# Two graph-attention layers followed by a shared-and-routed mixture-of-experts feed-forward

A Trainium2 kernel in raw Bass, and a series of changes to it. Each change is traced through the code, then its result is given.

The kernel takes the B = 4 graphs as two pairs; each pass of a `Fori` loop carries a pair through two attention layers, so there are SLOTS = 4 graph-layers of UNITS = 4 units of work per pass. The tensor queue computes features, scores, transposes and weighted sums into PSUM, the scalar queue copies and exponentiates, and the vector queue masks, normalises and applies the gates. After attention, the two shared experts run in PIECES = 10 column pieces per graph, and `down` accumulates their output in `ps_pt` for `save_base` to read. The gpsimd queue scatters the router's rows to DRAM slots, and a later loop runs the routed experts tile by tile and adds their rows into `out`. All order between engines comes from counted semaphores, many of whose waits carry the offset FREE = 1.

## The inputs

The reference program's inputs, by name, type and shape:

~~~text
x: float32 [4, 256, 256]
ctx_512: float32 [4, 256, 64]
g_xattn: float32 [1]
g_ffn: float32 [1]
L0_xattn_W0: float32 [8, 64, 32]
L0_xattn_a_self0: float32 [8, 32]
L0_xattn_a_neigh0: float32 [8, 32]
L0_xattn_b0: float32 [8, 32]
L0_xattn_W1: float32 [8, 256, 32]
L0_xattn_a_self1: float32 [8, 32]
L0_xattn_a_neigh1: float32 [8, 32]
L0_xattn_b1: float32 [8, 32]
L0_ffn_w_router: float32 [8, 256]
L0_ffn_wg: float32 [8, 640, 256]
L0_ffn_wu: float32 [8, 640, 256]
L0_ffn_wd: float32 [8, 256, 640]
L0_ffn_sg: float32 [2, 640, 256]
L0_ffn_su: float32 [2, 640, 256]
L0_ffn_sd: float32 [2, 256, 640]
~~~

## The kernel

This version passes the check below. Parts that the changes do not touch are left out, as marked.

~~~python
from contextlib import ExitStack
import concourse.bass as bass
from concourse import mybir
F32 = mybir.dt.float32
BF16 = mybir.dt.bfloat16
U32 = mybir.dt.uint32
I32 = mybir.dt.int32
ALU = mybir.AluOpType
ACT = mybir.ActivationFunctionType
AX = mybir.AxisListType
P = 128
B, N, D = 4, 256, 256
F_IN = 64
HEADS, FO = 8, 32
E, NSH, I = 8, 2, 640
T = B * N
HV = N // P
TT = T // P
KC = D // P
IC = I // P
TOPK = 2
SLOT_TILES = TOPK * TT + E - 1
REGION = T + P
REGIONS = E + 1
ROW = D + 8
W_COL, ID_COL = D, D + 1
QUAD = 4
UNITS = HV * HEADS // QUAD
LAYERS = 2
LEAK = 0.2
MASK = 1e10
EPS = 1e-5
BIG = 3.0e38
GU = 2 * I
W_EXP = KC * GU + IC * D
GATE_CHUNKS = ((0, 256), (256, 256), (512, 128))
PARTS = 3
SIDES = 2
PART_ROWS = 32 * PARTS
RAMPS = 12
PIECES = NSH * IC
SLOTS_IN = 6
PEELED = 4
ROUTED_LOOPS = (SLOT_TILES - 1 - PEELED) // SLOTS_IN
N_PARAMS = 2 * LAYERS * D + LAYERS * D + 2
FREE = 1
PAIR = 2
PAIRS = B // PAIR
SLOTS = PAIR * LAYERS
ALL_UNITS = SLOTS * UNITS
AHEAD = 3
DSTEP_PAIR = 90
def gate_col(i):
    c0, cw = GATE_CHUNKS[i * P // 256]
    return 2 * c0 + i * P - c0, 2 * c0 + cw + i * P - c0
def build(nc, x, ctx_t, w0, w1, params, w_router, w_experts, slots, out):
    with ExitStack() as stack:
        def sb(name, shape, dt=F32):
            return stack.enter_context(nc.sbuf_tensor(name, shape, dt))[(slice(None),) * len(shape)]
        def bank(name, shape, dt=F32):
            return stack.enter_context(nc.psum_tensor(name, shape, dt))[(slice(None),) * len(shape)]
        def sem(name):
            return stack.enter_context(nc.semaphore(name))
        weights = sb("weights", [P, (E + NSH) * W_EXP])
        rows = [[sb(f"rows{c}{k}", [P, HV, ROW]) for k in range(TOPK)] for c in range(PAIR)]
        x_norm_t = [sb(f"x_norm_t{c}", [P, KC, N]) for c in range(PAIR)]
# ... lines 67 to 70 left out
        tanh_gates = sb("tanh_gates", [P, 2])
        hidden = sb("hidden", [P, NSH * IC * N])
        hid_shared = hidden.rearrange("p (e i n) -> p e i n", e=NSH, i=IC)
        hid = hidden[:, 0:2 * I].rearrange("p (s i) -> p s i", s=2)
        hid_t = hidden[:, 2 * I:4 * I].rearrange("p (s i n) -> p s i n", s=2, i=IC)
        gate_tanh = sb("gate_tanh", [P, 3, N])
        gate_silu = sb("gate_silu", [P, 3, N])
        y_sb = sb("y_sb", [P, HV, D])
        tile_in = sb("tile_in", [P, SLOTS_IN, ROW])
        tile_t = sb("tile_t", [P, 2, KC, P])
        w1_sb = sb("w1_sb", [P, KC, D])
        wa_sb = sb("wa_sb", [P, 1 + KC, PART_ROWS])
        LATE = 4
        scratch_at = [(E - LATE) * W_EXP]
        def carve(shape, dt=F32):
# ... lines 86 to 91 left out
            assert scratch_at[0] <= E * W_EXP
            v = weights[:, a:a + n]
            if dt != F32:
                v = v.bitcast(dt)
            if len(shape) == 3:
                v = v.rearrange("p (a b) -> p a b", a=shape[1])
            return v
        x_in = [carve([P, HV, D]) for c in range(PAIR)]
        mask = [carve([P, HV, D]) for c in range(PAIR)]
        ctx_sb = [carve([P, N]) for c in range(PAIR)]
        w0_sb = carve([P, D])
        params_sb = carve([P, N_PARAMS])
        pick_self = carve([P, HEADS, N], BF16)
        pick_neigh = carve([P, HEADS, P], BF16)
        feat = [carve([P, HV, D]) for c in range(PAIR)]
        parts_t = [carve([P, N], BF16) for c in range(PAIR)]
        rest = carve([P, N])
        logits = carve([P, AHEAD, QUAD * N])
        probs_t = carve([P, 2, QUAD * HV * P])
        neg_max = carve([P, AHEAD, QUAD])
        sums = carve([P, PAIR, HV * HEADS])
        o_inv = carve([P, HV * HEADS])
        stats = [carve([P, HV, 8]) for c in range(PAIR)]
        att = carve([P, HV, D])
        elu = [carve([P, HV, D]) for c in range(PAIR)]
        h0_t = [carve([P, KC, N]) for c in range(PAIR)]
        wa_prod = logits
        a_of = params_sb[:, 0:2 * LAYERS * D].rearrange("p (l s h f) -> p l s h f", l=LAYERS, s=SIDES, h=HEADS)
        bias_of = params_sb[:, 2 * LAYERS * D:3 * LAYERS * D].rearrange("p (l d) -> p l d", l=LAYERS)
        gates = params_sb[:, 3 * LAYERS * D:3 * LAYERS * D + 2]
        ps_z = bank("ps_z", [P, 2, 512])
        ps_pt = bank("ps_pt", [P, QUAD * HV * P])
        ps_y = ps_pt.rearrange("p (h c d) -> p h c d", h=HV, c=PAIR)
        ps_f = bank("ps_f", [P, 512])
        ps_t = bank("ps_t", [P, 512])
        ps_o = bank("ps_o", [P, 512])
        ps_gu = bank("ps_gu", [P, 512])
        ps_chunk = (ps_z[:, 0, :], ps_z[:, 1, :], ps_gu)
        ld_w, ld_w1, ld_params = sem("ld_w"), sem("ld_w1"), sem("ld_params")
        ld_x = [sem(f"ld_x{c}") for c in range(PAIR)]
        ld_ctx = [sem(f"ld_ctx{c}") for c in range(PAIR)]
        ld_shared = sem("ld_shared")
        ld_expert = [sem(f"ld_expert{e}") for e in range(E)]
        const_step, ident_ready = sem("const_step"), sem("ident_ready")
        pick_ready, ramp_ready = sem("pick_ready"), sem("ramp_ready")
        gates_ready, wa_step, wa_ready = sem("gates_ready"), sem("wa_step"), sem("wa_ready")
        dstep, bn_ready, var_ready, inv_ready, mask_ready = sem("dstep"), sem("bn_ready"), sem("var_ready"), sem("inv_ready"), sem("mask_ready")
        dve_passed, pool_passed = sem("dve_passed"), sem("pool_passed")
        node_scores, feat_ready, feat_copied, parts_ready = sem("node_scores"), sem("feat_ready"), sem("feat_copied"), sem("parts_ready")
        z_ready, z_copied, bent_ready, max_ready = sem("z_ready"), sem("z_copied"), sem("bent_ready"), sem("max_ready")
        probs_ready, probs_turned, probs_copied = sem("probs_ready"), sem("probs_turned"), sem("probs_copied")
        o_ready, o_read, att_ready, exp_ready = sem("o_ready"), sem("o_read"), sem("att_ready"), sem("exp_ready")
        h0_ready, h0_turned, h0_copied = sem("h0_ready"), sem("h0_turned"), sem("h0_copied")
        x_norm_ready, x_norm_turned, x_norm_copied = sem("x_norm_ready"), sem("x_norm_turned"), sem("x_norm_copied")
        rows_copied, router_ready, router_exped = sem("rows_copied"), sem("router_ready"), sem("router_exped")
        both_ready, ranks_ready, sent_ready, st_rows, rows_sent = sem("both_ready"), sem("ranks_ready"), sem("sent_ready"), sem("st_rows"), sem("rows_sent")
        gu_ready, tanh_ready, silu_ready, hid_ready = sem("gu_ready"), sem("tanh_ready"), sem("silu_ready"), sem("hid_ready")
        y_ready, y_saved, st_base = sem("y_ready"), sem("y_saved"), sem("st_base")
        fill_step, st_fill, table_ready = sem("fill_step"), sem("st_fill"), sem("table_ready")
        r_gu, r_tanh, r_silu, r_hid = sem("r_gu"), sem("r_tanh"), sem("r_silu"), sem("r_hid")
        r_ht, r_htc, r_y, r_ysb = sem("r_ht"), sem("r_htc"), sem("r_y"), sem("r_ysb")
        r_ld = [sem(f"r_ld{i}") for i in range(SLOTS_IN)]
        r_xt, r_xtc, r_add = sem("r_xt"), sem("r_xtc"), sem("r_add")
        w_exp = weights.rearrange("p (e w) -> p e w", e=E + NSH)
        router_exp = sb("router_exp", [P, HV, E])
        score_r = sb("score_r", [P, HV, E])
# ... lines 158 to 186 left out
        def _(sp):
            def load_graph(n, c):
                sp.dma_start(ctx_sb[c][0:F_IN, :], ctx_t[n]).then_inc(ld_ctx[c], 16)
                sp.dma_start(x_in[c], x[n * N:(n + 1) * N, :].rearrange("(h p) d -> p h d", p=P)).then_inc(ld_x[c], 16)
            sp.dma_start(params_sb, params.rearrange("(o d) -> o d", o=1).to_broadcast([P, N_PARAMS])).then_inc(ld_params, 16)
            for n in range(PAIR):
                load_graph(n, n)
            sp.dma_start(w_exp[:, E:E + NSH, :], w_experts[E:E + NSH].rearrange("e p w -> p e w")).then_inc(ld_shared, 16)
            sp.wait_ge(fill_step, 3)
            fill = pad_row.rearrange("p (o r) -> p o r", o=1).to_broadcast([P, REGION // P, ROW])
# ... lines 197 to 209 left out
            def load_tile(j, slot):
                row = sp.value_load(row_i[0:1, bass.ds(j, 1)], min_val=0, max_val=REGION * REGIONS - P)
                sp.dma_start(tile_in[:, slot, :], slots[bass.ds(row, P), :]).then_inc(r_ld[slot], 16)
            for j in range(SLOTS_IN):
                load_tile(j, j)
            FULL = SLOT_TILES // SLOTS_IN - 1
# ... lines 216 to 225 left out
        def _(pool):
# ... lines 227 to 234 left out
            for part in range(PARTS):
                if part > 0:
                    pool.wait_ge(pick_ready, SIDES * part)
                for side in range(SIDES):
                    v = pick8[:, side, :]
                    pool.affine_select(out=v, in_=v, compare_op=ALU.not_equal, fill=1.0,
                                       base=-(32 * part + side * HEADS), pattern=[[-1, HEADS]],
                                       channel_multiplier=1).then_inc(pick_ready, 1)
            pool.memset(ones_bf, 1.0).then_inc(ramp_ready, 1)
            pool.memset(below, 1.0).then_inc(const_step, 1)
# ... lines 245 to 247 left out
            for ramp, step, first, mult in ((ramp_pri, -1, E, 0), (ramp_128, P, 0, 0), (ramp_tile, 1, 0, 0),
                                            (ramp_region, REGION, 0, 0), (next_row, REGION, 0, 0), (token_id, P, 0, 1)):
                pool.iota(ramp, pattern=[[step, ramp.shape[1]]], base=first, channel_multiplier=mult,
                          allow_small_or_imprecise_dtypes=True).then_inc(ramp_ready, 1)
            pool.memset(zero_row, 0.0).then_inc(fill_step, 1)
            pool.memset(pad_row, 0.0).then_inc(fill_step, 1)
# ... lines 254 to 259 left out
            def power(nth, c):
                pool.wait_ge(var_ready, nth + 1)
                pool.tensor_tensor(stats[c][:, :, 7:8], stats[c][:, :, 7:8], minus_half.rearrange("p (a o) -> p a o", o=1),
                                   ALU.pow).then_inc(inv_ready, 1)
            def copy_rows(n, c):
                pool.wait_ge(x_norm_ready, HV * n + HV)
                pool.sem_inc(pool_passed, 1)
                pool.tensor_copy(rows[c][1][:, :, 0:D], rows[c][0][:, :, 0:D]).then_inc(rows_copied, 1)
            def send_rows(n, c):
                pool.wait_ge(sent_ready, n + 1)
                pool.sem_inc(pool_passed, 1)
                for k in range(TOPK):
                    for half in range(HV):
                        pool.indirect_dma_start(
                            out=slots, out_offset=bass.IndirectOffsetOnAxis(ap=pos[:, c, k, half:half + 1], axis=0),
                            in_=rows[c][k][:, half, :], in_offset=None).then_inc(st_rows, 16)
            with pool.Fori(0, PAIRS) as p:
                for c in range(PAIR):
# ... lines 278 to 285 left out
                pool.sem_inc(rows_sent, 1)
            pool.wait_ge(st_base, 16 * (B + FREE))
            def add_tile(j, slot, y_slot):
                pool.wait_ge(r_ysb, j + 1)
                pool.sem_inc(pool_passed, 1)
                pool.indirect_dma_start(
                    out=out, out_offset=bass.IndirectOffsetOnAxis(ap=tile_in[:, slot, ID_COL:ID_COL + 1].bitcast(U32), axis=0),
                    in_=y_sb[:, y_slot, :], in_offset=None, compute_op=ALU.add).then_inc(r_add, 16)
                pool.wait_ge(r_add, 16 * (j + 1))
            with pool.Fori(0, SLOT_TILES // SLOTS_IN) as q:
# ... lines 296 to 300 left out
        def _(pe):
            def features(p, l):
                c = l % PAIR
                if l < PAIR:
                    pe.wait_ge(ld_ctx[c], 16 * (p + 1))
                    src = [(ctx_sb[c][0:F_IN, :], w0_sb[0:F_IN, :], wa_sb[0:F_IN, 0, :])]
                else:
                    pe.wait_ge(h0_copied, PAIR * p + c + 1)
                    src = [(h0_t[c][:, k, :], w1_sb[:, k, :], wa_sb[:, 1 + k, :]) for k in range(KC)]
                for k, (v, w, wa) in enumerate(src):
                    mm = pe.matmul(ps_t[0:PART_ROWS, 0:N], wa, v, start=(k == 0), stop=(k == len(src) - 1))
                mm.then_inc(node_scores, 1)
                for half in range(HV):
                    for k, (v, w, wa) in enumerate(src):
                        mm = pe.matmul(ps_f[:, half * D:(half + 1) * D], v[:, half * P:(half + 1) * P], w,
                                       start=(k == 0), stop=(k == len(src) - 1))
                mm.then_inc(feat_ready, 1)
            def scores(p, w):
                l, u = w // UNITS, w % UNITS
                half, quad = u // 2, u % 2
                v = parts_t[l % PAIR]
                if u == 0:
                    pe.wait_ge(parts_ready, SLOTS * p + l + 1)
                pe.wait_ge(z_copied, ALL_UNITS * p + w + FREE)
                for pair in range(QUAD // 2):
                    h = quad * QUAD + 2 * pair
                    pe.matmul(ps_z[:, pair, :], v[0:PART_ROWS, half * P:(half + 1) * P],
                              pick_self[0:PART_ROWS, h:h + 2, :], start=True, stop=False, skip_group_check=True)
                    for i in range(2):
                        mm = pe.matmul(ps_z[:, pair, i * N:(i + 1) * N], pick_neigh[0:PART_ROWS, h + i, :],
                                       v[0:PART_ROWS, :], start=False, stop=True, skip_group_check=True)
                mm.then_inc(z_ready, 1)
            def turn(p, w):
                n = ALL_UNITS * p + w
                pe.wait_ge(probs_ready, n + 1)
                pe.wait_ge(probs_copied, n + FREE)
                for i in range(QUAD * HV):
                    mm = pe.transpose(ps_pt[:, i * P:(i + 1) * P], logits[:, w % AHEAD, i * P:(i + 1) * P], ident)
                mm.then_inc(probs_turned, 1)
            def weigh(p, w):
                l, u = w // UNITS, w % UNITS
                half, quad = u // 2, u % 2
                if u == 0:
                    pe.wait_ge(feat_copied, SLOTS * p + l + 1)
                    pe.wait_ge(o_read, SLOTS * p + l + FREE)
                pe.wait_ge(probs_copied, ALL_UNITS * p + w + 1 + FREE)
                for i in range(QUAD):
                    h = quad * QUAD + i
                    for m in range(HV):
                        mm = pe.matmul(ps_o[:, half * D + h * FO:half * D + (h + 1) * FO],
                                       probs_t[:, w % 2, (i * HV + m) * P:(i * HV + m + 1) * P],
                                       feat[l % PAIR][:, m, h * FO:(h + 1) * FO],
                                       start=(m == 0), stop=(m == HV - 1))
                if u == UNITS - 1:
                    mm.then_inc(o_ready, 1)
            def turn_rows(src, done):
                for half in range(HV):
                    for k in range(KC):
                        mm = pe.transpose(ps_t[:, (k * HV + half) * P:(k * HV + half + 1) * P],
                                          src[:, half, k * P:(k + 1) * P], ident)
                mm.then_inc(done, 1)
            def turn_x_norm(p, c):
                pe.wait_ge(x_norm_ready, HV * (PAIR * p + c + 1))
                turn_rows(rows[c][0], x_norm_turned)
            def router(p, c):
                pe.wait_ge(x_norm_copied, PAIR * p + c + 1)
                if c > 0:
                    pe.wait_ge(router_exped, PAIR * p + c)
                for half in range(HV):
                    for k in range(KC):
                        mm = pe.matmul(ps_f[:, half * E:(half + 1) * E], x_norm_t[c][:, k, half * P:(half + 1) * P],
                                       router_w[:, k, :], start=(k == 0), stop=(k == KC - 1))
                mm.then_inc(router_ready, 1)
            def ranks(p, c):
                pe.wait_ge(both_ready, PAIR * p + c + 1)
                if c == 0:
                    pe.wait_ge(o_read, SLOTS * (p + 1) + FREE)
                first, second = both_bf[:, 0:E], both_bf[:, E:2 * E]
                pe.matmul(ps_o[:, 0:E], below, first, start=True, stop=True)
                pe.matmul(ps_o[:, E:2 * E], below, second, start=True, stop=False)
                pe.matmul(ps_o[:, E:2 * E], ones_bf, first, start=False, stop=True)
                pe.matmul(ps_o[:, 2 * E:3 * E], ones_bf, first, start=True, stop=False)
                pe.matmul(ps_o[:, 2 * E:3 * E], ones_bf, second, start=False, stop=True).then_inc(ranks_ready, 1)
            def gate_up(p, c, i):
                m = PIECES * c + i
                if m >= 3:
                    pe.wait_ge(hid_ready, PAIR * PIECES * p + m - 2)
                base = (E + i // IC) * W_EXP
                for part, col in enumerate(gate_col(i % IC)):
                    for k in range(KC):
                        a = base + k * GU + col
                        mm = pe.matmul(ps_chunk[m % 3][:, part * N:(part + 1) * N], weights[:, a:a + P],
                                       x_norm_t[c][:, k, :], start=(k == 0), stop=(k == KC - 1))
                mm.then_inc(gu_ready, 1)
            def down(p, c, e):
                pe.wait_ge(hid_ready, PIECES * (PAIR * p + c) + IC * (e + 1))
                if c > 0 and e == 0:
                    pe.wait_ge(y_saved, PAIR * p + c)
                for half in range(HV):
                    for i in range(IC):
                        a = (E + e) * W_EXP + KC * GU + i * D
                        mm = pe.matmul(ps_y[:, half, c, :], hid_shared[:, e, i, half * P:(half + 1) * P], weights[:, a:a + D],
                                       start=(e == 0 and i == 0), stop=(e == NSH - 1 and i == IC - 1))
                if e == NSH - 1:
                    mm.then_inc(y_ready, 1)
            pe.wait_ge(ident_ready, 1)
            pe.wait_ge(ld_w, 32)
            pe.wait_ge(ld_w1, 16)
            pe.wait_ge(wa_ready, 1)
            with pe.Fori(0, PAIRS) as p:
                features(p, 0)
                scores(p, 0)
                scores(p, 1)
                for w in range(ALL_UNITS):
                    l, u = w // UNITS, w % UNITS
                    if u == 2 and l < SLOTS - 1:
                        if l >= 1:
                            pe.wait_ge(h0_ready, PAIR * p + l)
                            turn_rows(elu[l - 1], h0_turned)
                        turn(p, w)
                        features(p, l + 1)
                        weigh(p, w - 1)
                        scores(p, w + 2)
                    else:
                        if w + 2 < ALL_UNITS:
                            scores(p, w + 2)
                        turn(p, w)
                        if w > 0:
                            weigh(p, w - 1)
                turn_x_norm(p, 0)
                weigh(p, ALL_UNITS - 1)
                router(p, 0)
                pe.wait_ge(ld_shared, 16)
                for c in range(PAIR):
                    for i in range(PIECES):
                        gate_up(p, c, i)
                        if i == 6:
                            ranks(p, c)
                    if c == 0:
                        turn_x_norm(p, 1)
                    down(p, c, 0)
                    if c == 0:
                        router(p, 1)
                    down(p, c, 1)
                pe.wait_ge(router_exped, PAIR * (p + 1))
                pe.wait_ge(sent_ready, PAIR * (p + 1))
                pe.wait_ge(y_saved, PAIR * (p + 1))
            for e in range(E):
                pe.wait_ge(ld_expert[e], 16)
            def turn_in(q, r):
                j = SLOTS_IN * q + r
                pe.wait_ge(r_ld[r % SLOTS_IN], 16 * (q + r // SLOTS_IN + 1))
                if not isinstance(j, int) or j >= 1:
                    pe.wait_ge(r_xtc, j)
                for k in range(KC):
                    mm = pe.transpose(ps_t[:, k * P:(k + 1) * P], tile_in[:, r % SLOTS_IN, k * P:(k + 1) * P], ident)
                mm.then_inc(r_xt, 1)
            def gate_chunk(q, r, c, off):
                j = SLOTS_IN * q + r
                c0, cw = GATE_CHUNKS[c]
                if c == 0:
                    pe.wait_ge(r_xtc, j + 1)
                if not isinstance(j, int) or j >= 1:
                    pe.wait_ge(r_hid, 3 * j + c - 2)
                for k in range(KC):
                    mm = pe.matmul(ps_chunk[c][:, 0:2 * cw], tile_t[:, r % 2, k, :],
                                   weights[:, bass.ds(off + (k * GU + 2 * c0), 2 * cw)],
                                   start=(k == 0), stop=(k == KC - 1))
                mm.then_inc(r_gu, 1)
            def expert_at(q, r):
                e = pe.value_load(expert_i[0:1, bass.ds(SLOTS_IN * q + r, 1)], min_val=0, max_val=E - 1)
                return e * W_EXP
            def turn_hidden(q, r):
                j = SLOTS_IN * q + r
                pe.wait_ge(r_hid, 3 * j + 3)
                if not isinstance(j, int) or j >= 1:
                    pe.wait_ge(r_htc, j)
                for i in range(IC):
                    mm = pe.transpose(ps_pt[:, i * P:(i + 1) * P], hid[:, r % 2, i * P:(i + 1) * P], ident)
                mm.then_inc(r_ht, 1)
            def down_tile(q, r):
                j = SLOTS_IN * q + r
                off = expert_at(q, r)
                pe.wait_ge(r_htc, j + 1)
                if not isinstance(j, int) or j >= 1:
                    pe.wait_ge(r_ysb, j)
                for i in range(IC):
                    mm = pe.matmul(ps_o[:, 0:D], hid_t[:, r % 2, i, :],
                                   weights[:, bass.ds(off + (KC * GU + i * D), D)], start=(i == 0), stop=(i == IC - 1))
                mm.then_inc(r_y, 1)
            def step(q, r):
                s = SLOTS_IN * q + r
# ... lines 493 to 515 left out
        def _(act):
# ... lines 517 to 519 left out
            act.dma_start(w0_sb[0:F_IN, :], w0).then_inc(ld_w, 16)
            act.dma_start(w1_sb, w1.rearrange("(k p) n -> p k n", p=P)).then_inc(ld_w1, 16)
            act.dma_start(router_w, w_router.rearrange("(k p) e -> p k e", p=P)).then_inc(ld_w, 16)
            act.wait_ge(ld_params, 16)
            act.activation(tanh_gates, gates, ACT.Tanh).then_inc(gates_ready, 1)
            def copy_features(p, l):
                act.wait_ge(feat_ready, SLOTS * p + l + 1)
                act.activation(feat[l % PAIR].rearrange("p a d -> p (a d)"), ps_f, ACT.Copy).then_inc(feat_copied, 1)
            def copy_scores(p, w):
                act.wait_ge(z_ready, ALL_UNITS * p + w + 1)
                act.activation(logits[:, w % AHEAD, :], ps_z.rearrange("p a n -> p (a n)"), ACT.Copy).then_inc(z_copied, 1)
            def exponent(p, w):
                l, u = w // UNITS, w % UNITS
                act.wait_ge(max_ready, ALL_UNITS * p + w + 1)
                for i in range(QUAD):
                    v = logits[:, w % AHEAD, i * N:(i + 1) * N]
                    s = u * QUAD + i
                    ins = act.activation(v, v, ACT.Exp, bias=neg_max[:, w % AHEAD, i:i + 1], scale=-1.0,
                                         accum_out=sums[:, l % PAIR, s:s + 1])
                ins.then_inc(probs_ready, 1)
            def copy_turned(p, w):
                act.wait_ge(probs_turned, ALL_UNITS * p + w + 1)
                act.activation(probs_t[:, w % 2, :], ps_pt, ACT.Copy).then_inc(probs_copied, 1)
            def elu_exponent(p, l):
                act.wait_ge(att_ready, SLOTS * p + l + 1)
                act.activation(att_exp, att, ACT.Exp).then_inc(exp_ready, 1)
            def copy_h0(p, c):
                act.wait_ge(h0_turned, PAIR * p + c + 1)
                act.activation(h0_t[c].rearrange("p k n -> p (k n)"), ps_t, ACT.Copy).then_inc(h0_copied, 1)
            def copy_x_norm(p, c):
                act.wait_ge(x_norm_turned, PAIR * p + c + 1)
                act.activation(x_norm_t[c].rearrange("p k n -> p (k n)"), ps_t, ACT.Copy).then_inc(x_norm_copied, 1)
            def router_exponent(p, c):
                n = PAIR * p + c
                act.wait_ge(router_ready, n + 1)
                if c > 0:
                    act.wait_ge(both_ready, n)
                act.activation(router_exp, ps_f[:, 0:HV * E].rearrange("p (a e) -> p a e", a=HV), ACT.Exp, scale=-1.0).then_inc(router_exped, 1)
            def tanh_piece(p, c, i):
                s = (PIECES * c + i) % 3
                act.wait_ge(gu_ready, PIECES * (PAIR * p + c) + i + 1)
                act.activation(gate_tanh[:, s, :], ps_chunk[s][:, 0:N], ACT.Tanh, scale=0.5).then_inc(tanh_ready, 1)
            with act.Fori(0, PAIRS) as p:
# ... lines 563 to 584 left out
                for c in range(PAIR):
# ... lines 586 to 590 left out
                    n = PAIR * p + c
                    act.wait_ge(y_saved, n + 1)
                    act.dma_start(out[bass.ds(n * N, N), :].rearrange("(h p) d -> p h d", p=P), y_sb).then_inc(st_base, 16)
            def copy_in(q, r):
                act.wait_ge(r_xt, SLOTS_IN * q + r + 1)
                act.activation(tile_t[:, r % 2, :, :].rearrange("p a b -> p (a b)"), ps_t[:, 0:D], ACT.Copy).then_inc(r_xtc, 1)
# ... lines 597 to 618 left out
        def _(dve):
# ... lines 620 to 622 left out
            def link(ins):
                count[0] += 1
                ins.then_inc(dstep, 1)
                dve.wait_ge(dstep, base[0] + count[0])
            dve.wait_ge(ld_params, 16)
            dve.wait_ge(ld_w, 32)
            dve.wait_ge(ld_w1, 16)
            dve.wait_ge(const_step, 4)
            n_wa = 0
# ... lines 632 to 644 left out
            ins.then_inc(wa_ready, 1)
            dve.wait_ge(pick_ready, SIDES * PARTS)
            dve.tensor_copy(pick_self, pick8[:, 0, :].rearrange("p (h o) -> p h o", o=1).to_broadcast([P, HEADS, N]))
            dve.tensor_copy(pick_neigh, pick8[:, 1, :].rearrange("p (h o) -> p h o", o=1).to_broadcast([P, HEADS, P]))
            def normalise(src, c, nth):
                for half in range(HV):
                    dve.bn_stats(stats[c][:, half, 0:6], src[:, half, :]).then_inc(bn_ready, 1)
                dve.wait_ge(bn_ready, HV * (nth + 1))
                dve.sem_inc(dve_passed, 1)
                for half in range(HV):
                    ins = dve.bn_aggr(stats[c][:, half, 6:8], stats[c][:, half, 0:6])
                link(ins)
                dve.tensor_scalar(stats[c][:, :, 7:8], stats[c][:, :, 7:8], EPS, None, ALU.add).then_inc(var_ready, 1)
                dve.wait_ge(inv_ready, nth + 1)
            def make_mask(p, c):
                dve.wait_ge(ld_x[c], 16 * (p + 1))
                normalise(x_in[c], c, 2 * PAIR * p + c)
                for half in range(HV):
                    ins = dve.tensor_scalar(mask[c][:, half, :], x_in[c][:, half, :], stats[c][:, half, 6:7], stats[c][:, half, 7:8],
                                            ALU.subtract, ALU.mult)
                link(ins)
                dve.tensor_scalar(mask[c], mask[c], 1.0, MASK, ALU.subtract, ALU.mult).then_inc(mask_ready, 1)
            def split_scores(p, l):
                dve.wait_ge(node_scores, SLOTS * p + l + 1)
                v, z = parts_t[l % PAIR], ps_t[0:PART_ROWS, 0:N]
                link(dve.tensor_copy(v[0:PART_ROWS, :], z))
                link(dve.tensor_tensor(rest[0:PART_ROWS, :], z, v[0:PART_ROWS, :], ALU.subtract))
                link(dve.tensor_copy(v[0:64, :], rest[0:64, :]))
                dve.tensor_tensor(v[0:32, :], rest[0:32, :], v[0:32, :], ALU.subtract).then_inc(parts_ready, 1)
            def mask_max(p, w):
                l, u = w // UNITS, w % UNITS
                n = ALL_UNITS * p + w
                if w in (0, UNITS):
                    dve.wait_ge(mask_ready, PAIR * p + l + 1)
                dve.wait_ge(z_copied, n + 1 + FREE)
                z = logits[:, w % AHEAD, :]
                dve.scalar_tensor_tensor(out=z, in0=z, scalar=LEAK, in1=z, op0=ALU.mult, op1=ALU.max).then_inc(bent_ready, 1)
# ... lines 682 to 688 left out
            def finish(p, l):
# ... lines 690 to 692 left out
                dve.tensor_tensor(att.rearrange("p a (h f) -> p (a h) f", h=HEADS), ps_o.rearrange("p (h f) -> p h f", f=FO),
                                  o_inv.rearrange("p (h o) -> p h o", o=1).to_broadcast([P, HV * HEADS, FO]), ALU.mult
                                  ).then_inc(o_read, 1)
                dve.wait_ge(o_read, n + 1 + FREE)
                dve.tensor_tensor(att, att, bias_of[:, l // PAIR, :].rearrange("p (o d) -> p o d", o=1).to_broadcast([P, HV, D]),
                                  ALU.add).then_inc(att_ready, 1)
                dve.wait_ge(att_ready, n + 1)
                link(dve.tensor_scalar(elu[c], att, 0.0, -1.0, ALU.max, ALU.add))
                dve.wait_ge(exp_ready, n + 1)
                ins = dve.scalar_tensor_tensor(out=elu[c], in0=att_exp, scalar=1.0, in1=elu[c], op0=ALU.min, op1=ALU.add)
                if l < PAIR:
                    ins.then_inc(h0_ready, 1)
                else:
                    link(ins)
            def after_attention(p, c):
                n = PAIR * p + c
                link(dve.scalar_tensor_tensor(out=x1[c], in0=elu[c], scalar=tanh_gates[:, 0:1], in1=x_in[c],
                                              op0=ALU.mult, op1=ALU.add))
                normalise(x1[c], c, 2 * PAIR * p + PAIR + c)
                dve.wait_ge(rows_sent, p + FREE)
                for half in range(HV):
                    dve.tensor_scalar(rows[c][0][:, half, 0:D], x1[c][:, half, :], stats[c][:, half, 6:7], stats[c][:, half, 7:8],
                                      ALU.subtract, ALU.mult).then_inc(x_norm_ready, 1)
            def silu_up(n, ready_tanh, ready_silu, ready_hid, s, w, gate, up, dst):
                dve.wait_ge(ready_tanh, n + 1)
                dve.scalar_tensor_tensor(out=gate_silu[:, s, 0:w], in0=gate_tanh[:, s, 0:w], scalar=1.0, in1=gate,
                                         op0=ALU.add, op1=ALU.mult).then_inc(ready_silu, 1)
                dve.wait_ge(ready_silu, n + 1)
                dve.scalar_tensor_tensor(out=dst, in0=gate_silu[:, s, 0:w], scalar=0.5, in1=up,
                                         op0=ALU.mult, op1=ALU.mult).then_inc(ready_hid, 1)
            def shared_piece(p, c, i):
                s = (PIECES * c + i) % 3
                silu_up(PIECES * (PAIR * p + c) + i, tanh_ready, silu_ready, hid_ready, s, N, ps_chunk[s][:, 0:N],
                        ps_chunk[s][:, N:2 * N], hid_shared[:, i // IC, i % IC, :])
            def save_base(p, c):
                n = PAIR * p + c
                dve.wait_ge(y_ready, n + 1)
                dve.wait_ge(st_base, 16 * (n + FREE))
                dve.scalar_tensor_tensor(out=y_sb, in0=ps_y[:, :, c, :],
                                         scalar=tanh_gates[:, 1:2], in1=x1[c], op0=ALU.mult, op1=ALU.add).then_inc(y_saved, 1)
            def over_experts(ap):
                return ap.rearrange("p (t o) -> p t o", o=1).to_broadcast([P, HV, E])
            def over_tiles(ap, n=HV):
                return ap.rearrange("p (o e) -> p o e", o=1).to_broadcast([P, n, E])
            def te(ap):
                return ap.rearrange("p (t e) -> p t e", e=E)
            def choose(p, c):
                dve.wait_ge(router_exped, PAIR * p + c + 1)
                link(dve.tensor_scalar(score_r, router_exp, 1.0, None, ALU.add))
                link(dve.reciprocal(score_r, score_r))
                for k in range(TOPK):
                    link(dve.tensor_reduce(best[:, k, :], score_r, AX.X, ALU.max))
                    link(dve.tensor_tensor(te(tmp_r), score_r, over_experts(best[:, k, :]), ALU.is_equal))
                    link(dve.tensor_tensor(te(tmp_r), te(tmp_r), over_tiles(ramp_pri), ALU.mult))
                    link(dve.tensor_reduce(top_r, te(tmp_r), AX.X, ALU.max))
                    link(dve.tensor_tensor(te(sel[:, k, :]), te(tmp_r), over_experts(top_r), ALU.is_equal))
                    if k == 0:
                        link(dve.scalar_tensor_tensor(out=score_r, in0=te(sel[:, 0, :]), scalar=-4.0, in1=score_r,
                                                      op0=ALU.mult, op1=ALU.add))
                dve.tensor_tensor(both_bf, sel[:, 0, :], sel[:, 1, :], ALU.add).then_inc(both_ready, 1)
            def place(p, c):
                link(dve.tensor_tensor(top_r, best[:, 0, :], best[:, 1, :], ALU.add))
                link(dve.reciprocal(top_r, top_r))
                dve.wait_ge(ranks_ready, PAIR * p + c + 1)
                link(dve.tensor_tensor(te(before), te(ps_o[:, 0:HV * E]), over_tiles(next_row), ALU.add))
                link(dve.tensor_tensor(next_row, next_row, ps_o[:, HV * E:(HV + 1) * E], ALU.add))
                dve.wait_ge(rows_copied, PAIR * p + c + 1)
                for k in range(TOPK):
                    link(dve.tensor_tensor(best[:, k, :], best[:, k, :], top_r, ALU.mult))
# ... lines 762 to 793 left out
            with dve.Fori(0, PAIRS) as p:
# ... lines 795 to 825 left out
                assert count[0] == DSTEP_PAIR, count[0]
            dve.wait_ge(st_base, 16 * (B + FREE))
            def hidden_chunk(q, r, c):
                c0, cw = GATE_CHUNKS[c]
                silu_up(3 * (SLOTS_IN * q + r) + c, r_tanh, r_silu, r_hid, c, cw, ps_chunk[c][:, 0:cw],
                        ps_chunk[c][:, cw:2 * cw], hid[:, r % 2, c0:c0 + cw])
            def scale_output(q, r):
                j = SLOTS_IN * q + r
                dve.wait_ge(r_y, j + 1)
                if not isinstance(j, int) or j >= 2:
                    dve.wait_ge(r_add, 16 * (j - 1))
                dve.tensor_scalar(y_sb[:, r % 2, :], ps_o[:, 0:D], tile_in[:, r % SLOTS_IN, W_COL:W_COL + 1], None, ALU.mult
                                  ).then_inc(r_ysb, 1)
            def step(q, r):
                s = SLOTS_IN * q + r
                inner = not isinstance(s, int)
                if inner or s < SLOT_TILES:
                    hidden_chunk(q, r, 0)
                if inner or s >= 2:
                    scale_output(q, r - 2)
                if inner or s < SLOT_TILES:
                    hidden_chunk(q, r, 1)
                    hidden_chunk(q, r, 2)
# ... lines 849 to 855 left out
def kernel(x, ctx_512, g_xattn, g_ffn, L0_xattn_W0, L0_xattn_a_self0, L0_xattn_a_neigh0, L0_xattn_b0,
# ... lines 857 to 861 left out
    from concourse.bass_utils import run_bass_kernel_spmd
    def expert_rows(gate, up, down):
        n = gate.shape[0]
        g = np.asarray(gate).transpose(0, 2, 1).reshape(n, KC, P, I)
        u = np.asarray(up).transpose(0, 2, 1).reshape(n, KC, P, I)
        cols = []
        for c0, cw in GATE_CHUNKS:
            cols += [g[..., c0:c0 + cw], u[..., c0:c0 + cw]]
        gu = np.concatenate(cols, -1).transpose(0, 2, 1, 3).reshape(n, P, KC * GU)
        d = np.asarray(down).transpose(0, 2, 1).reshape(n, IC, P, D).transpose(0, 2, 1, 3).reshape(n, P, IC * D)
        return np.concatenate([gu, d], -1)
# ... lines 873 to 886 left out
    args = {n: nc.dram_tensor(n, a.shape, mybir.dt.from_np(a.dtype), kind="ExternalInput").ap()
            for n, a in arrays.items()}
    args["slots"] = nc.dram_tensor("slots", (REGIONS * REGION, ROW), mybir.dt.float32, kind="Internal").ap()
    args["out"] = nc.dram_tensor("out", (T + P, D), mybir.dt.float32, kind="ExternalOutput").ap()
# ... lines 891 to 894 left out
~~~

## The check

Each version is built for the chip and then run in the instruction-level simulator with its race detector on. The run must end, and the outputs must be finite and agree with the reference within bounds. A version can fail by a data race (a PSUM bank conflict among them), a semaphore race, a deadlock, NaN or inf, wrong values, a read of memory that it has not written, or a refusal by the build. The simulator fills memory that was never written with NaN and refuses most reads of bytes that still belong to an earlier tile.

## Change 1, to the kernel above

~~~diff
--- before.py
+++ after.py
@@ -383,6 +383,10 @@
                 pe.matmul(ps_o[:, 2 * E:3 * E], ones_bf, second, start=False, stop=True).then_inc(ranks_ready, 1)
             def gate_up(p, c, i):
                 m = PIECES * c + i
+                if m == 0:
+                    pe.wait_ge(x_norm_copied, PAIR * p + 1)
+                if m == 1:
+                    pe.wait_ge(z_copied, ALL_UNITS * (p + 1) + FREE)
                 if m >= 3:
                     pe.wait_ge(hid_ready, PAIR * PIECES * p + m - 2)
                 base = (E + i // IC) * W_EXP
@@ -405,11 +409,12 @@
                     mm.then_inc(y_ready, 1)
             pe.wait_ge(ident_ready, 1)
             pe.wait_ge(ld_w, 32)
-            pe.wait_ge(ld_w1, 16)
             pe.wait_ge(wa_ready, 1)
+            pe.wait_ge(pick_ready, 2)
             with pe.Fori(0, PAIRS) as p:
                 features(p, 0)
                 scores(p, 0)
+                features(p, 1)
                 scores(p, 1)
                 for w in range(ALL_UNITS):
                     l, u = w // UNITS, w % UNITS
~~~

The change adds x_norm_copied and z_copied waits to gate_up, swaps the pe queue's ld_w1 wait for a pick_ready one, and adds a features(p, 1) call between scores(p, 0) and scores(p, 1). Two things are to be checked: whether ps_f has been read by copy_features(p, 0) before features(p, 1) writes it, and whether node_scores and feat_ready rise exactly SLOTS times per pass.

`copy_features(p, 0)` on the act queue reads all 512 columns of `ps_f` after `feat_ready` and then raises `feat_copied`, which the pe queue awaits in `weigh`. Between `features(p, 0)` and the new `features(p, 1)` stands `scores(p, 0)`. Its `parts_ready` comes from `split_scores`, which `node_scores` releases, and `features` raises `node_scores` before its `ps_f` matmuls. Its `z_copied` wait is for 1 at p = 0; `copy_scores(p, 0)` needs the `z_ready` that `scores(p, 0)` raises after that wait, so the 1 was there earlier. `ld_ctx[1]` counts a load.

None of these waits follows the copy's read. The tensor engine can therefore write `ps_f` while the scalar engine reads it. `ps_f` is one bank, and the PSUM page of the Trainium skill makes simultaneous access by two engines to one bank and quadrant a collision.

For the counts, the loop still calls `features(p, l + 1)` at u == 2 for l = 0, 1, 2. With `features(p, 0)` and the added call that is five increments per pass against SLOTS = 4. This second fault is met later, because the `ps_f` conflict arises in the first pass before the loop over w.

Verdict: it fails with a data race.

Result: the version failed with a data race.

~~~text
PsumBankConflict: PSUM bank conflict (core 0): PE WRITE(ps_f) and the earlier Activation READ(ps_f) both use PSUM bank 4, partitions 0-31, and nothing orders them: the earlier instruction is Activation instruction #5 and engine PE is only synchronized with Activation instructions through #4. Two engines may not access one 2048-byte PSUM bank within the same 32-partition quadrant at the same time, reads included and whether or not their bytes overlap (here partitions 0-127 on Activation and 0-127 on PE): the bank is one single-ported RAM per partition and the hardware does not arbitrate. On trn2 the NEFF runs to completion and NRT reports TRAINIUM_NC_ERROR_TYPE_PSUM_COLLISION (NRT_EXEC_COMPLETED_WITH_ERR, code 1004), a colliding read can return corrupted data and a colliding Activation or DVE write is mostly dropped; measured for every pairing of a PE write, an Activation read or write and a DVE read or write in one block, clean across quadrants and across banks. Order the two with a semaphore wait, or put them on different banks. (neuron-cc's scheduler fences such pairs, in a pass concourse does not run; Tile serializes the accesses to each PSUM bank.)
[cut]
~~~

## Change 2, to the kernel above

This one passes the check and is taken as given; later changes start from it.

~~~diff
--- before.py
+++ after.py
@@ -394,8 +394,6 @@
                 mm.then_inc(gu_ready, 1)
             def down(p, c, e):
                 pe.wait_ge(hid_ready, PIECES * (PAIR * p + c) + IC * (e + 1))
-                if c > 0 and e == 0:
-                    pe.wait_ge(y_saved, PAIR * p + c)
                 for half in range(HV):
                     for i in range(IC):
                         a = (E + e) * W_EXP + KC * GU + i * D
~~~

## Change 3, on top of change 2

~~~diff
--- before.py
+++ after.py
@@ -392,14 +392,16 @@
                         mm = pe.matmul(ps_chunk[m % 3][:, part * N:(part + 1) * N], weights[:, a:a + P],
                                        x_norm_t[c][:, k, :], start=(k == 0), stop=(k == KC - 1))
                 mm.then_inc(gu_ready, 1)
-            def down(p, c, e):
-                pe.wait_ge(hid_ready, PIECES * (PAIR * p + c) + IC * (e + 1))
-                for half in range(HV):
+            def down(p, c, half):
+                for e in range(NSH):
+                    if half == 0:
+                        pe.wait_ge(hid_ready, PIECES * (PAIR * p + c) + IC * (e + 1))
                     for i in range(IC):
                         a = (E + e) * W_EXP + KC * GU + i * D
-                        mm = pe.matmul(ps_y[:, half, c, :], hid_shared[:, e, i, half * P:(half + 1) * P], weights[:, a:a + D],
+                        mm = pe.matmul(ps_pt[:, c * 512 + half * D:c * 512 + (half + 1) * D],
+                                       hid_shared[:, e, i, half * P:(half + 1) * P], weights[:, a:a + D],
                                        start=(e == 0 and i == 0), stop=(e == NSH - 1 and i == IC - 1))
-                if e == NSH - 1:
+                if half == HV - 1:
                     mm.then_inc(y_ready, 1)
             pe.wait_ge(ident_ready, 1)
             pe.wait_ge(ld_w, 32)
~~~

The change makes down run per half instead of per expert, and has it write ps_pt at c * 512 + half * D. Two things are to be checked: whether the half 0 group is complete before half 1 issues start=True in the same bank, and whether the columns that save_base reads through ps_y are those that down writes for that graph.

`down(p, c, half)` now runs both values of e inside one call, so NSH * IC = 10 matmuls for one half are issued before the other half's first. `start` is true at e == 0 and i == 0, and `stop` falls on the tenth. The TensorE page of the Trainium skill states that matmuls start and complete in program order. Half 0 is complete when half 1's start=True clears the written bits of the bank, and nothing accumulates onto half 0 afterwards. This place holds.

The columns differ. `down` writes at `c * 512 + half * D`: graph 0 at 0–255 and 256–511, graph 1 at 512–767 and 768–1023. `save_base` still reads `ps_y[:, :, c, :]`, where `"p (h c d) -> p h c d"` puts half h of graph c at h * 512 + c * 256. For graph 0 that is 0–255 and 512–767; for graph 1 it is 256–511 and 768–1023.

Half 1 of graph 0 is taken from columns that no graph 0 matmul of `down` writes. Half 0 of graph 1 is taken from graph 0's half 1. Both are scaled by `tanh_gates[:, 1:2]` and added to `x1[c]`, so half of the rows get a wrong base.

Verdict: it gives wrong values.

Result: the version gave wrong values.

~~~text
output 0 (4, 256, 256): relative error 8.327e-02 (under 2e-2 is asked for); farthest at (2, 187, 3): -1.1618117094039917 for -0.12297700345516205
~~~

## Change 4, on top of change 2

~~~diff
--- before.py
+++ after.py
@@ -397,8 +397,10 @@
                 for half in range(HV):
                     for i in range(IC):
                         a = (E + e) * W_EXP + KC * GU + i * D
-                        mm = pe.matmul(ps_y[:, half, c, :], hid_shared[:, e, i, half * P:(half + 1) * P], weights[:, a:a + D],
-                                       start=(e == 0 and i == 0), stop=(e == NSH - 1 and i == IC - 1))
+                        mm = pe.matmul(ps_pt[:, c * 512 + half * D:c * 512 + (half + 1) * D],
+                                       hid_shared[:, e, i, half * P:(half + 1) * P], weights[:, a:a + D],
+                                       start=(e == 0 and i == 0), stop=(e == NSH - 1 and i == IC - 1),
+                                       skip_group_check=True)
                 if e == NSH - 1:
                     mm.then_inc(y_ready, 1)
             pe.wait_ge(ident_ready, 1)
@@ -726,7 +728,7 @@
                 n = PAIR * p + c
                 dve.wait_ge(y_ready, n + 1)
                 dve.wait_ge(st_base, 16 * (n + FREE))
-                dve.scalar_tensor_tensor(out=y_sb, in0=ps_y[:, :, c, :],
+                dve.scalar_tensor_tensor(out=y_sb, in0=ps_pt[:, c * 512:(c + 1) * 512].rearrange("p (h d) -> p h d", h=HV),
                                          scalar=tanh_gates[:, 1:2], in1=x1[c], op0=ALU.mult, op1=ALU.add).then_inc(y_saved, 1)
             def over_experts(ap):
                 return ap.rearrange("p (t o) -> p t o", o=1).to_broadcast([P, HV, E])
~~~

The change places both halves of a graph's down output in one 512-column range of ps_pt, reads that range in save_base, and passes skip_group_check=True. Two things are to be checked: whether save_base reads exactly the columns that down writes, and whether half 0's e == 0 partial sum is still accumulated onto at e == 1, after half 1's start=True matmul in that bank.

`down` writes `ps_pt` columns `c * 512 + half * D` to `c * 512 + (half + 1) * D`: 0–255 and 256–511 for graph 0, 512–767 and 768–1023 for graph 1. `save_base` reads `c * 512` to `(c + 1) * 512` and splits it into two halves of 256. These columns and their order agree, so the first place holds.

A graph's 512 fp32 columns are one 2 KiB bank. The call with e == 0 issues IC = 5 matmuls for half 0, the first with start=True, and then five for half 1, again with start=True at i == 0. The PSUM page of the Trainium skill states that such a matmul clears the written bits, not the data, of the whole bank over the quadrants it writes. Its output covers 128 partitions, which is all four quadrants, so half 0's bits are cleared while its e == 0 sum lies there.

At e == 1 half 0's first matmul has start=False, finds the bits clear and overwrites; the other four add to that. `skip_group_check=True` does not restore the bits. Half 1 keeps both experts, but rows 0–127 of every graph lose the first shared expert, and a chip loses them likewise.

Verdict: it gives wrong values.

Result: the version gave wrong values.

~~~text
output 0 (4, 256, 256): relative error 3.469e-02 (under 2e-2 is asked for); farthest at (2, 58, 254): 0.15472076833248138 for 0.2784270644187927
~~~
